# A change to a kernel

A Trainium2 kernel in raw Bass. Each change is traced through the code before it is run; then its result is given, and at the end why.

## The inputs

From the reference program:

~~~python
kernel_name = 'mk_gnn_ffn_d1_gnn_r8_961ee9'
~~~

The reference program's inputs, by name, type and shape:

~~~text
x: float32 [6250, 768]
src: int32 [100000]
dst: int32 [100000]
L0_gnn_W1: float32 [768, 768]
L0_gnn_b1: float32 [768]
L0_gnn_W2: float32 [768, 768]
L0_gnn_b2: float32 [768]
L0_ffn_phi: float32 [768, 32, 32]
L0_ffn_scale: float32 [1]
L0_ffn_w1: float32 [32, 768, 384]
L0_ffn_b1: float32 [32, 384]
L0_ffn_w2: float32 [32, 384, 768]
L0_ffn_b2: float32 [32, 768]
~~~

## The kernel

This version passes the check below. Parts that the changes do not touch are left out, as marked.

~~~python
from contextlib import ExitStack
import concourse.bass as bass
from concourse import mybir
F32 = mybir.dt.float32
F16 = mybir.dt.float16
I32 = mybir.dt.int32
ALU = mybir.AluOpType
ACT = mybir.ActivationFunctionType
AX_X = mybir.AxisListType.X
P = 128
N = 6250
D = 768
E = 100000
DC = D // P
NBR = (N + P - 1) // P
# ... lines 16 to 20 left out
CT = 17
CW = 18
NT = NBR * CT
ACCS = 4
# ... lines 25 to 30 left out
NS = 32
K = NX * NS
H = 384
HC = H // P
# ... lines 35 to 45 left out
def wait(eng, sem, value):
    if isinstance(value, int) and value <= 0:
        return
    eng.wait_ge(sem, value)
# ... lines 50 to 65 left out
class Chain:
    def __init__(self, eng, sem):
        self.eng, self.sem, self.n, self.base = eng, sem, 0, 0
    def at(self, base):
# ... lines 70 to 74 left out
def gnn_ffn(nc, x, src, dst, W1, b1, W2, b2, phi, scale, w1, eb1, w2, eb2, out):
# ... lines 76 to 84 left out
    with ExitStack() as top:
        def sb(name, shape, dt):
            return top.enter_context(nc.sbuf_tensor(name, shape, dt))
# ... lines 88 to 92 left out
        tab = sb("tab", [1, 4 * NBR], I32)
# ... lines 94 to 114 left out
        with ExitStack() as mid:
# ... lines 116 to 119 left out
            with ExitStack() as conv:
                def sbc(name, shape, dt):
                    return conv.enter_context(nc.sbuf_tensor(name, shape, dt))
                Ws = sbc("Ws", [P, 4 * DC * D], F16)
                brow1 = sbc("brow1", [P, D], F32)
                inv1 = sbc("inv1", [P, 1], F32)
                out2 = sbc("out2", [P, 1], F32)
# ... lines 127 to 132 left out
def prepare(nc, x, src, dst, src_pad, dst_pad, tab_dram, x_pad, acc, dloc, idx, tab, dinv, dinv_as,
            lnf, lnb, valid, ident16, iota_x, table1, W1, W2, w_in):
    with ExitStack() as ctx:
# ... lines 136 to 139 left out
        def sb(name, shape, dt):
            return ctx.enter_context(nc.sbuf_tensor(name, shape, dt))
        def ps(name, shape, dt):
            return ctx.enter_context(nc.psum_tensor(name, shape, dt))
        TR = 6
        WB = DC * K // D
# ... lines 146 to 151 left out
        ident32 = sb("ident32", [P, P], F32)
# ... lines 153 to 163 left out
        stage = arena[:, :].rearrange("p (s d) -> p s d", s=TR)
        ones16 = sb("ones16", [P, P], F16)
        zeros16 = sb("zeros16", [P, P], F16)
# ... lines 167 to 178 left out
        tiles = sb("tiles", [P, NBR], F32)
# ... lines 180 to 198 left out
        t_b = sb("t_b", [P, NBR], F32)
# ... lines 200 to 223 left out
        psC = ps("psC", [P, 512], F32)
# ... lines 225 to 239 left out
        rooted = sem("rooted")
# ... lines 241 to 268 left out
        with nc.Block() as block:
            @block.sync
            def _(sp):
# ... lines 272 to 297 left out
                for b in range(NBR):
# ... lines 299 to 301 left out
                    at = b - (WB + DC - 1)
                    if at >= 0 and at % 2 == 0 and at // 2 < 2 * DC:
                        half, c = divmod(at // 2, DC)
# ... lines 305 to 326 left out
            def _(act):
                for b in range(NBR):
# ... lines 329 to 331 left out
                    nc.scalar.activation(unused[:, b % 2, :], acc[:, b, :], ACT.Copy, accum_out=total[:, b:b + 1]).then_inc(totals, 1)
                act.wait_ge(totals, NBR)
                nc.scalar.activation(nmean[:, :], total[:, :], ACT.Copy, scale=-1.0 / D).then_inc(means, 1)
# ... lines 335 to 340 left out
                nc.scalar.activation(dinv[:, 0:NBR], deg[:, 0:NBR], ACT.Sqrt).then_inc(rooted, 1)
                act.wait_ge(var_ready, 1)
                nc.scalar.activation(rstd[:, :], rstd[:, :], ACT.Sqrt).then_inc(std_ready, 1)
                def normalise(b):
                    if b < NBR and by_scalar(b):
                        nc.scalar.activation(acc[:, b, :], acc[:, b, :], ACT.Identity, bias=lnb[:, b:b + 1], scale=lnf[:, b:b + 1]).then_inc(y_ready, 1)
# ... lines 347 to 350 left out
                for b in range(NBR):
# ... lines 352 to 356 left out
                    nc.scalar.activation(stage[:, b % TR, 0:D], acc[:, b, :], ACT.Copy).then_inc(row_hi, 1)
                    normalise(b + AHEAD)
            @block.tensor
            def _(pe):
                pe.wait_ge(consts, 5)
                pe.wait_ge(dst_f, 1)
                for q in range(QC):
                    mm = nc.tensor.transpose(psT[:, q * P:(q + 1) * P], work[:, q, :], ident32[:, :])
                mm.then_inc(dst_t, 1)
                nc.tensor.matmul(psD[:, 0:NBR], ident16[:, :], ones16[:, 0:NBR], start=True, stop=False, skip_group_check=True)
                def count(i):
                    for s in range(2):
# ... lines 369 to 371 left out
                        for t in range(HT):
                            mm = nc.tensor.matmul(psD[:, 0:NBR], oh_lo[:, s, :, t], oh_hi[:, s, :, t], start=False, stop=False, skip_group_check=True)
                        mm.then_inc(oh_used, 1)
                rounds(pe, nround, count)
                nc.tensor.matmul(psD[:, 0:NBR], zeros16[:, :], ones16[:, 0:NBR], start=False, stop=True, skip_group_check=True).then_inc(deg_done, 1)
                pe.wait_ge(deg_read, 2)
                nc.tensor.matmul(psC[:, 0:NBR], ones32[:, :], cnt[:, :], start=True, stop=True).then_inc(cnt_sum, 1)
# ... lines 379 to 381 left out
                for q in range(QC):
                    nc.tensor.transpose(psT[:, q * P:(q + 1) * P], work2[:, q, :], ident32[:, :])
                    mm = nc.tensor.transpose(psU[:, q * P:(q + 1) * P], work[:, q, :], ident32[:, :])
                mm.then_inc(tiles_t, 1)
            @block.vector
            def _(v):
# ... lines 388 to 392 left out
                v.memset(zeros16[:, :], 0.0).then_inc(consts, 1)
                v.memset(ones32[:, :], 1.0).then_inc(consts, 1)
                v.memset(ones_b[:, :], 1.0)
                v.memset(dloc[:, NT:NT + CW - CT], -1.0)
                v.memset(tab_i[:, :, 3:4], 0)
                v.wait_ge(iotas, 6)
                v.tensor_copy(iota_x[:, :, :], iota_j[:, :].unsqueeze(2).to_broadcast([P, P, CW])).then_inc(codes, 1)
                v.tensor_scalar(ident16[:, :], diff[:, :], 0.0, None, ALU.is_equal).then_inc(consts, 1)
                v.tensor_scalar(ident32[:, :], diff[:, :], 0.0, None, ALU.is_equal).then_inc(consts, 1)
# ... lines 402 to 414 left out
                def hot_nodes(i):
                    for s in range(2):
                        c = 2 * i + s
                        wait(v, oh_used, c - 1)
                        v.tensor_tensor(
                            oh_lo[:, s], iota_x[:, :, 0:HT],
                            lo16[:, bass.ds(c * HT, HT)].unsqueeze(1).to_broadcast([P, P, HT]), ALU.is_equal).then_inc(lo_ready, 1)
                        v.tensor_tensor(
                            oh_hi[:, s], iota_x[:, 0:NBR, 0:HT],
                            hi16[:, bass.ds(c * HT, HT)].unsqueeze(1).to_broadcast([P, NBR, HT]), ALU.is_equal).then_inc(hi_ready, 1)
# ... lines 425 to 430 left out
                link(v.tensor_tensor_scan(cum[:, :], ones_b[:, :], psC[:, 0:NBR], 0.0, ALU.mult, ALU.add))
                link(v.tensor_tensor(lead[:, :], cum[:, :], psC[:, 0:NBR], ALU.subtract))
                link(v.tensor_copy(int_b[:, :], lead[:, :]))
                link(v.tensor_scalar(int_b[:, :], int_b[:, :], 7, None, ALU.arith_shift_right))
                link(v.tensor_copy(ft[:, :], int_b[:, :]))
                link(v.tensor_scalar(cum[:, :], cum[:, :], -1.0, None, ALU.add))
                link(v.tensor_copy(int_b[:, :], cum[:, :]))
# ... lines 438 to 445 stand in the diff
                link(v.scalar_tensor_tensor(lack[:, :], over[:, :], -1.0, small[:, :], ALU.mult, ALU.mult))
                link(v.tensor_tensor(over[:, :], over[:, :], big[:, :], ALU.mult))
                for to, of in ((lack_s, lack), (over_s, over), (small_s, small), (big_s, big)):
                    link(v.tensor_tensor_scan(to[:, :], ones_b[:, :], of[:, :], 0.0, ALU.mult, ALU.add))
                link(v.tensor_tensor(lack_x[:, :], lack_s[:, :], lack[:, :], ALU.subtract))
                v.wait_ge(sq_ready, NBR)
                v.tensor_scalar(rstd[:, :], squares[:, :], 1.0 / D, EPS_LN, ALU.mult, ALU.add).then_inc(var_ready, 1)
                v.wait_ge(rooted, 1)
# ... lines 454 to 461 left out
                for q, row in enumerate((lack_x, over_s)):
                    v.tensor_tensor(pos_b[:, q, :], row[:, :], ident32[:, 0:NBR], ALU.mult).then_inc(placed, 1)
                link(v.scalar_tensor_tensor(t_b[:, :], small[:, :], FAR, over_s[:, :], ALU.mult, ALU.add))
                v.wait_ge(placed, 2)
                link(v.tensor_reduce(pos_of[:, :], pos_b, AX_X, ALU.add))
                link(v.tensor_scalar(cmp_b[:, 0, :], t_b[:, :], pos_of[:, 0:1], None, ALU.is_le))
                link(v.scalar_tensor_tensor(t_b[:, :], big[:, :], FAR, lack_x[:, :], ALU.mult, ALU.add))
                link(v.tensor_scalar(cmp_b[:, 1, :], t_b[:, :], pos_of[:, 1:2], None, ALU.is_lt))
# ... lines 470 to 472 left out
                for q in range(3):
                    v.tensor_scalar(diag_b[:, q, :], ident32[:, 0:NBR], found_b[:, q:q + 1], None, ALU.mult).then_inc(diag_r, 1)
# ... lines 475 to 482 left out
                link(v.scalar_tensor_tensor(own_b[:, :], own_b[:, :], float(CT), big[:, :], ALU.add, ALU.mult))
                link(v.tensor_tensor(t_b[:, :], tiles[:, :], small[:, :], ALU.mult))
                link(v.tensor_tensor(own_b[:, :], own_b[:, :], t_b[:, :], ALU.add))
                link(v.tensor_tensor(gave[:, :], tiles[:, :], own_b[:, :], ALU.subtract))
                link(v.tensor_tensor_scan(gave_s[:, :], ones_b[:, :], gave[:, :], 0.0, ALU.mult, ALU.add))
                link(v.tensor_tensor(gave_x[:, :], gave_s[:, :], gave[:, :], ALU.subtract))
                link(v.tensor_scalar(t_b[:, :], big_s[:, :], -1.0, None, ALU.add))
                link(v.tensor_copy(int_b[:, :], t_b[:, :]))
# ... lines 491 to 497 left out
                link(v.tensor_tensor(t_b[:, :], ft[:, :], gave[:, :], ALU.add))
                link(v.scalar_tensor_tensor(code_own[:, :], t_b[:, :], 8192.0, code_own[:, :], ALU.mult, ALU.add))
# ... lines 500 to 566 left out
                def low_halves(first, last):
                    for b in range(first, last):
# ... lines 569 to 574 left out
                        v.tensor_tensor(stage[:, b % TR, D:2 * D], acc[:, b, :], stage[:, b % TR, 0:D], ALU.subtract).then_inc(row_lo, 1)
# ... lines 576 to 613 left out
def own_sum(eng, tab, i):
    w = eng.value_load(tab[0:1, 4 * i + 1:4 * i + 2], min_val=0, max_val=255)
    return eng.snap(w >> 6).with_bounds(min_val=0, max_val=ACCS - 1)
def donor_sum(eng, tab, i):
    return eng.value_load(tab[0:1, 4 * i + 2:4 * i + 3], min_val=0, max_val=ACCS - 1)
def pieces(mem, sizes):
    at = 0
    for n in sizes:
        yield mem[:, at:at + n]
        at += n
def first_layer(nc, table, table2, w_in, b1, b2, phi, scale, Ws, brow, brow2, inv, out2, idx, dloc, tab, dinv, dinv_as, dinv_s2,
                dinv_g, phi_h, phi_l, scl, phi_f, phi_mem, ident16, iota_x, rows_mem, sums_mem, misc_mem):
    with ExitStack() as ctx:
        sems = phase_semaphores(nc, ctx)
# ... lines 628 to 630 left out
        def sb(name, shape, dt):
            return ctx.enter_context(nc.sbuf_tensor("a_" + name, shape, dt))
        acc, own, pick, tmp, v2, h2 = pieces(sums_mem, (ACCS * D, 2 * D, P * CW, D, D, D))
        acc = acc.rearrange("p (a d) -> p a d", a=ACCS)
        own = own.bitcast(F16).rearrange("p (s d) -> p s d", s=2)
        pick = pick.bitcast(F16).rearrange("p (s n t) -> p s n t", s=2, t=CW)
        v2 = v2.bitcast(F16).rearrange("p (h d) -> p h d", h=2)
        h2 = h2.bitcast(F16).rearrange("p (h d) -> p h d", h=2)
        ring = rows_mem[:, :].rearrange("p (t d) -> p t d", t=CT)
        W1s = tuple(p.rearrange("p (c d) -> p c d", c=DC) for p in pieces(Ws, (DC * D, DC * D)))
        W2s = tuple(p.rearrange("p (c d) -> p c d", c=DC) for p in pieces(Ws[:, 2 * DC * D:], (DC * D, DC * D)))
        Wf1 = phi_f[:, :, :].rearrange("p c k -> p (c k)")[:, 0:DC * D]
        Wf2 = phi_mem[:, 0:2 * DC * D].bitcast(F32)
        sqw = Ws[:, 2 * DC * D:].bitcast(F32)
        norm, sq0, sq1 = pieces(phi_mem[:, :].bitcast(F32), (K, K, K))
        sq = (sq0, sq1)
        SQ_AT = 4
        NORM_AT = SQ_AT + DC + 2
        RECIP_AT = NORM_AT + 1
# ... lines 650 to 653 left out
        zeros = sb("zeros", [P, 1], F32)
        ones32 = sb("ones32", [P, P], F32)
        f1 = sb("f1", [P, 1], F32)
        ident32 = sb("ident32", [P, P], F32)
# ... lines 658 to 660 left out
        mx = sb("mx", [P, 2], F32)
# ... lines 662 to 666 left out
        sc1 = sb("sc1", [P, 1], F32)
        sc2 = sb("sc2", [P, 1], F32)
        sh = sb("sh", [P, 1], F32)
        st = sb("st", [P, 1], F32)
        invh = sb("invh", [P, 1], F32)
        invt = sb("invt", [P, 1], F32)
        base = sb("base", [P, D], F32)
# ... lines 674 to 682 stand in the diff
        (cleared, picked, consumed, based, owned, evicted, zeroed, wiped, v_hi, v_lo, v_turned, vt_hi, vt_lo, prod1, biased, h_hi, h_f, h_lo, h_turned,
         ht_hi, ht_lo, prod2, t_hi, t_lo) = (sem(n) for n in (
             "cleared", "picked", "consumed", "based", "owned", "evicted", "zeroed", "wiped", "v_hi", "v_lo", "v_turned", "vt_hi", "vt_lo", "prod1", "biased",
             "h_hi", "h_f", "h_lo", "h_turned", "ht_hi", "ht_lo", "prod2", "t_hi", "t_lo"))
        w1_in, w2_in = w_in
        (b_in, p_in, ones, f1_r, bsq_r, sq2_r, col_part, f1_sum, col_sum, maxed, allmax, scaled, hi1, hi2, lo1, lo2,
         bound_r, bound_s, out_r, sqp_r, sqp_sum, normed, rooted, unit, hip, lop, f1_read, mx_turned, top_r, dve) = (sem(n) for n in (
             "b_in", "p_in", "ones", "f1_r", "bsq_r", "sq2_r", "col_part", "f1_sum", "col_sum", "maxed", "allmax", "scaled",
             "hi1", "hi2", "lo1", "lo2", "bound_r", "bound_s", "out_r", "sqp_r", "sqp_sum", "normed", "rooted", "unit", "hip", "lop", "f1_read", "mx_turned", "top_r", "dve"))
        ps_s = ps_t[:, :, :].rearrange("p h n -> p (h n)").bitcast(F32)
        def flat(ap):
            return ap[:, :, :].rearrange("p c n -> p (c n)")
        def acc_rows(a):
            return acc[:, bass.ds(a, 1), :].rearrange("p o d -> p (o d)")
        with nc.Block() as block:
            @block.sync
            def _(sp):
                for i in range(NBR + 3):
                    if i < NBR:
                        b = own_block(sp, tab, i)
                        wait(sp, based, 2 * (i - 1))
                        sp.dma_start(own[:, i % 2, :], table[bass.ds(b * P, P), :]).then_inc(self_in[i % 2], 16)
                    if i == 0:
                        sp.dma_start(brow[:, :], b1.rearrange("(o d) -> o d", o=1).to_broadcast([P, D])).then_inc(b_in, 16)
                    if i == SQ_AT - 1:
                        sp.wait_ge(lo1, 1)
                        sp.dma_start(phi_f[:, :, :], phi.rearrange("(c p) e s -> p c (e s)", p=P)).then_inc(p_in, 16)
                        sp.dma_start(scl[:, :], scale.rearrange("(o d) -> o d", o=1).to_broadcast([P, 1])).then_inc(p_in, 16)
                        sp.dma_start(brow2[:, :], b2.rearrange("(o d) -> o d", o=1).to_broadcast([P, D])).then_inc(p_in, 16)
                    j = i - 3
                    if j >= 0:
                        b = own_block(sp, tab, j)
                        sp.wait_ge(t_hi, j + 1)
                        sp.wait_ge(t_lo, j + 1)
                        sp.dma_start(table2[bass.ds(b * P, P), :], stage[:, j % 2, :]).then_inc(stored[j % 2], 16)
                sp.wait_ge(stored[0], 16 * ((NBR + 1) // 2))
                sp.wait_ge(stored[1], 16 * (NBR // 2))
            @block.gpsimd
            def _(pool):
                for k in range(NT):
                    t = k % CT
                    wait(pool, consumed, k - CT + 1)
                    pool.indirect_dma_start(out=ring[:, t, :], out_offset=None, in_=table,
# ... lines 726 to 734 stand in the diff
                        if c == 0:
                            act.wait_ge(p_in, 48)
                            act.wait_ge(lo2, 1)
                        wait(act, sqp_sum, c - 2)
                        nc.scalar.activation(norm if c == 0 else sq[c % 2], phi_f[:, c, :], ACT.Square).then_inc(sqp_r, 1)
                    c = i - HIGH_AT
                    if 0 <= c < DC:
# ... lines 742 to 748 stand in the diff
                nc.scalar.activation(u[:, :], brow[:, :], ACT.Square, accum_out=bsq[:, :]).then_inc(bsq_r, 1)
                act.wait_ge(w2_in, 16 * DC)
                act.wait_ge(f1_r, 1)
# ... lines 752 to 765 stand in the diff
                        if i == 0:
                            act.wait_ge(col_part, 1)
                            nc.scalar.activation(flat(W2s[0]), Wf2, ACT.Copy, scale=sc2[:, 0:1]).then_inc(hi2, 1)
                            act.wait_ge(bound_r, 1)
                            nc.scalar.activation(top2[:, :], top2[:, :], ACT.Sqrt).then_inc(bound_s, 1)
                    j = i - 1
                    if j >= 0:
                        act.wait_ge(prod2, j + 1)
# ... lines 774 to 780 stand in the diff
                    if i < NBR:
# ... lines 782 to 787 stand in the diff
                        nc.scalar.activation(h2[:, 0, :], u[:, :], ACT.Relu, scale=dinv_s2[:, bass.ds(b, 1)]).then_inc(h_hi, 1)
                        act.wait_ge(h_turned, i + 1)
                        act.wait_ge(prod1, i + 1)
                        nc.scalar.activation(vT[:, 0, :], ps_t[:, 0, 0:D], ACT.Copy).then_inc(ht_hi, 1)
            @block.vector
            def _(v):
                def choose(i):
                    v.tensor_tensor(pick[:, i % 2], iota_x[:, :, :],
                                    dloc[:, i * CT:i * CT + CW].unsqueeze(1).to_broadcast([P, P, CW]), ALU.is_equal).then_inc(picked, 1)
                link = Chain(v, dve)
                def weight_maxima():
                    v.wait_ge(w1_in, 16 * DC)
                    v.tensor_reduce(mx[:, 0:1], Wf1, AX_X, ALU.max, apply_absolute_value=True).then_inc(maxed, 1)
                    v.wait_ge(w2_in, 16 * DC)
                    v.tensor_reduce(mx[:, 1:2], Wf2, AX_X, ALU.max, apply_absolute_value=True).then_inc(maxed, 1)
                def weight_scales():
                    v.wait_ge(b_in, 16)
                    link(v.tensor_reduce(bm[:, :], brow[:, :], AX_X, ALU.max, apply_absolute_value=True))
                    v.wait_ge(mx_turned, 1)
                    link(v.tensor_reduce(top[:, :], ps_o[0:2, 0:P], AX_X, ALU.max))
                    v.tensor_scalar(top_d[:, :], ident32[0:2, 0:2], top[:, 0:1], None, ALU.mult).then_inc(top_r, 1)
                    v.wait_ge(allmax, 1)
                    link(v.tensor_copy(wm[:, :], ps_o[:, 512:514]))
                    link(v.scalar_tensor_tensor(bm[:, :], wm[:, 0:1], float(D), bm[:, :], ALU.mult, ALU.add))
                    power_scale(nc, v, link, wm[:, 0:1], pw[:, :], sc1[:, :], inv[:, :], TOP)
                    power_scale(nc, v, link, wm[:, 1:2], pw[:, :], sc2[:, :], out2[:, :], TOP)
# ... lines 814 to 817 left out
                def column_sums():
                    v.wait_ge(sq2_r, 1)
                    v.wait_ge(bsq_r, 1)
                    half = 3 * D
                    link(v.tensor_tensor(sqw[:, 0:half], sqw[:, 0:half], sqw[:, half:2 * half], ALU.add))
                    link(v.tensor_tensor(u[:, :], sqw[:, 0:D], sqw[:, D:2 * D], ALU.add))
                    v.tensor_tensor(u[:, :], u[:, :], sqw[:, 2 * D:3 * D], ALU.add).then_inc(col_part, 1)
                def weight_halves():
                    v.wait_ge(hi1, 1)
                    v.scalar_tensor_tensor(flat(W1s[1]), Wf1, sc1[:, 0:1], flat(W1s[0]), ALU.mult, ALU.subtract).then_inc(lo1, 1)
                    v.wait_ge(f1_sum, 1)
                    v.tensor_scalar(top2[:, :], ps_s[:, 0:1], 1.001 * D, None, ALU.mult).then_inc(f1_read, 1)
                    v.wait_ge(f1_read, 1)
                    link(v.tensor_tensor(top2[:, :], top2[:, :], bsq[:, :], ALU.add))
                    v.wait_ge(col_sum, 1)
                    link(v.tensor_reduce(col[:, :], ps_o[:, 0:D], AX_X, ALU.max))
                    link(v.scalar_tensor_tensor(top2[:, :], top2[:, :], 2.0, col[:, :], ALU.mult, ALU.mult))
                    v.nop().then_inc(bound_r, 1)
                def out_scales():
                    v.wait_ge(bound_s, 1)
                    power_scale(nc, v, link, top2[:, :], pw[:, :], st[:, :], invt[:, :], TOP)
                    link(v.tensor_tensor(out2[:, :], out2[:, :], invh[:, :], ALU.mult))
                    link(v.tensor_tensor(out2[:, :], out2[:, :], st[:, :], ALU.mult))
                    link(v.tensor_scalar(dinv_g[:, :], dinv[:, :], invt[:, 0:1], None, ALU.mult))
                    v.nop().then_inc(out_r, 1)
                def phi_parts(i):
# ... lines 844 to 848 left out
                    if i == NORM_AT:
                        v.wait_ge(rooted, 1)
# ... lines 851 to 856 left out
                    c = i - UNIT_AT
                    if 0 <= c < DC:
                        v.tensor_tensor(phi_f[:, c, :], phi_f[:, c, :], norm, ALU.mult).then_inc(unit, 1)
                    c = i - HIGH_AT - 1
                    if 0 <= c < DC:
                        v.wait_ge(unit, DC)
# ... lines 863 to 868 stand in the diff
                weight_maxima()
                v.memset(acc[:, :, :], 0.0).then_inc(cleared, 1)
# ... lines 871 to 884 stand in the diff
                column_sums()
                for i in range(NBR + 1):
                    if i < NBR:
                        b = own_block(v, tab, i)
                        to = donor_sum(v, tab, i)
                        v.wait_ge(consumed, CT * (i + 1))
                        wait(v, v_hi, i)
# ... lines 892 to 898 stand in the diff
                        if i == 0:
# ... lines 900 to 919 stand in the diff
                            v.scalar_tensor_tensor(flat(W2s[1]), Wf2, sc2[:, 0:1], flat(W2s[0]), ALU.mult, ALU.subtract).then_inc(lo2, 1)
                        v.wait_ge(prod1, i + 1)
                        wait(v, h_lo, i)
                        v.scalar_tensor_tensor(u[:, :], ps_o[:, 0:D], inv[:, 0:1], brow[:, :], ALU.mult, ALU.add).then_inc(biased, 1)
                        v.wait_ge(biased, i + 1)
                        v.tensor_scalar(tmp[:, :], u[:, :], dinv_s2[:, bass.ds(b, 1)], 0.0, ALU.mult, ALU.max).then_inc(h_f, 1)
                        v.wait_ge(h_f, i + 1)
                        v.wait_ge(h_hi, i + 1)
                        v.tensor_tensor(h2[:, 1, :], tmp[:, :], h2[:, 0, :], ALU.subtract).then_inc(h_lo, 1)
                        v.wait_ge(h_turned, i + 1)
# ... lines 930 to 940 stand in the diff
                    for half in range(2):
# ... lines 942 to 1018 stand in the diff
                 rows_mem, sums_mem, misc_mem, w1, w2, w1_first, w2_place, w1_in, w2_in):
    with ExitStack() as ctx:
        sems = phase_semaphores(nc, ctx)
        def sem(name):
            sems.append(nc.alloc_semaphore("m_" + name))
            return sems[-1]
        def sb(name, shape, dt):
            return ctx.enter_context(nc.sbuf_tensor("m_" + name, shape, dt))
        RING = 14
        XN = 6
        DW = 4
# ... lines 1030 to 1033 left out
        acc, own, pick, tmp, xb = pieces(sums_mem, (ACCS * D, 2 * D, P * CW, D, 2 * D))
        acc = acc.rearrange("p (a d) -> p a d", a=ACCS)
        own = own.bitcast(F16).rearrange("p (s d) -> p s d", s=2)
        pick = pick.bitcast(F16).rearrange("p (s n t) -> p s n t", s=2, t=CW)
        xb = xb.rearrange("p (s d) -> p s d", s=2)
        ring = rows_mem[:, 0:RING * 2 * D].rearrange("p (t d) -> p t d", t=RING)
        zeros = sb("zeros", [P, 1], F32)
        base = sb("base", [P, D], F32)
        xn = sb("xn", [P, XN, 2, D], F16)
        xT = sb("xT", [P, 2, D], F16)
        lg, dwf, cst = pieces(misc_mem, (K, K, K))
        cst = cst.bitcast(F16)
        dw = sb("dw", [P, DW, 2, K], F16)
# ... lines 1047 to 1057 left out
        part = ctx.enter_context(nc.psum_tensor("m_part", [P, 3 * 512], F32))
        ps_t = ctx.enter_context(nc.psum_tensor("m_ps_t", [P, 1024], F16))
        ps_l = ctx.enter_context(nc.psum_tensor("m_ps_l", [P, K], F32))
        ps_s = ctx.enter_context(nc.psum_tensor("m_ps_s", [P, 2, 512], F32))
# ... lines 1062 to 1066 left out
        (cleared, picked, consumed, based, evicted, zeroed, wiped, scaled_u, x2_r, stats, var_r, rooted, coef, xn_hi, xn_f, xn_lo, hi_turned, lo_turned,
         xt_hi, xt_lo, logits, lg_r, maxed, shifted, expd, cexp, zs, dwf_r, dw_hi, dw_lo, rz_r, cw_hi, cw_lo, unit_r, added) = (sem(n) for n in (
             "cleared", "picked", "consumed", "based", "evicted", "zeroed", "wiped", "scaled_u", "x2_r", "stats", "var_r", "rooted", "coef", "xn_hi", "xn_f",
             "xn_lo", "hi_turned", "lo_turned", "xt_hi", "xt_lo", "logits", "lg_r", "maxed", "shifted", "expd", "cexp", "zs", "dwf_r", "dw_hi",
             "dw_lo", "rz_r", "cw_hi", "cw_lo", "unit_r", "added"))
        dve = sem("dve")
        OWN = ((0, 0, 512), (1024, 512, D))
        DON = ((512, 0, 512), (1280, 512, D))
        def acc_rows(a):
            return acc[:, bass.ds(a, 1), :].rearrange("p o d -> p (o d)")
# ... lines 1077 to 1092 left out
        with nc.Block() as block:
            @block.sync
            def _(sp):
                for i in range(NBR + 3):
                    if i < NBR:
                        b = own_block(sp, tab, i)
                        wait(sp, based, 2 * (i - 1))
                        sp.dma_start(own[:, i % 2, :], table[bass.ds(b * P, P), :]).then_inc(self_in[i % 2], 16)
                    j = i - 2
                    if 0 <= j < NBR:
                        b2 = own_block(sp, tab, j)
                        sp.wait_ge(x2_r, j + 1)
                        sp.dma_start(x2_dram[bass.ds(b2 * P, P), :], xb[:, j % 2, :]).then_inc(x2_out[j % 2], 16)
                    if i < NBR:
                        wait(sp, xn_f, i - 1)
                        wait(sp, x2_out[i % 2], 16 * (i // 2))
                        sp.dma_start(xb[:, i % 2, :], x_pad[bass.ds(b * P, P), :]).then_inc(x_in[i % 2], 16)
# ... lines 1110 to 1114 left out
                    if 0 <= k < NBR:
# ... lines 1116 to 1118 left out
                        sp.dma_start(cw_dram[bass.ds(b3 * P, P), :], cst[:, :]).then_inc(cw_out, 16)
                sp.wait_ge(x2_out[0], 16 * ((NBR + 1) // 2))
                sp.wait_ge(x2_out[1], 16 * (NBR // 2))
                sp.wait_ge(evicted, 2 * NBR)
                sp.wait_ge(zeroed, NBR)
# ... lines 1124 to 1137 left out
            def _(act):
                def wipe():
                    nc.scalar.activation(part[:, :], zeros[:, :].to_broadcast([P, 3 * 512]), ACT.Copy).then_inc(wiped, 1)
# ... lines 1141 to 1179 left out
            def _(v):
                link = Chain(v, dve)
                def choose(i):
                    v.tensor_tensor(pick[:, i % 2], iota_x[:, :, :],
                                    dloc[:, i * CT:i * CT + CW].unsqueeze(1).to_broadcast([P, P, CW]), ALU.is_equal).then_inc(picked, 1)
# ... lines 1185 to 1211 left out
                for i in range(1, last):
                    j, k = i - 1, i - 2
                    if 0 <= j < NBR:
                        b = own_block(v, tab, j)
                        to = donor_sum(v, tab, j)
# ... lines 1217 to 1219 left out
                        theirs = acc_rows(to)
# ... lines 1221 to 1291 left out
            def _(pe):
                for i in range(last):
                    j, k = i - 1, i - 2
                    def steps(first, stop):
                        if i >= NBR:
                            return
                        for t in range(first, stop):
                            n = CT * i + t
                            pe.wait_ge(gathered[n % RING], 16 * (n // RING + 1))
                            bit = pe.snap((w >> t) & 1)
                            to = (pe.snap(bit << 9), pe.snap(bit << 8))
                            for half in range(2):
                                for (at, f, e), off in zip(OWN, to):
                                    mm = nc.tensor.matmul(part[:, bass.ds(off + at, e - f)], pick[:, i % 2, :, t],
                                                          ring[:, n % RING, half * D + f:half * D + e],
                                                          start=False, stop=(t == CT - 1 and half == 1), skip_group_check=True)
                            mm.then_inc(consumed, 1)
                    def unit(n):
# ... lines 1310 to 1316 left out
                        for q in bins:
                            for xh, dh in ((0, 0), (0, 1), (1, 0)):
                                mm = nc.tensor.matmul(ps_s[:, u % 2, :], spread(xn[:, q % XN, xh, :], DC)[:, c, :], dw[:, q % DW, dh, a:a + 512],
# ... lines 1320 to 1323 left out
                    if 0 <= k < NBR:
# ... lines 1325 to 1327 left out
                        for c in range(DC):
                            for half, ph in ((0, phi_h), (0, phi_l), (1, phi_h)):
                                for a in (0, 512):
                                    mm = nc.tensor.matmul(ps_l[:, a:a + 512], xT[:, half, c * P:(c + 1) * P], ph[:, c, a:a + 512],
# ... lines 1332 to 1342 left out
                    if 0 <= j < NBR:
                        pe.wait_ge(xn_hi, j + 1)
                        wait(pe, xt_lo, j)
                        for c in range(DC):
                            mm = nc.tensor.transpose(ps_t[:, c * P:(c + 1) * P], xn[:, j % XN, 0, c * P:(c + 1) * P], ident16[:, :])
# ... lines 1348 to 1350 left out
                    if 0 <= j < NBR:
                        pe.wait_ge(xn_lo, j + 1)
                        pe.wait_ge(xt_hi, j + 1)
                        for c in range(DC):
                            mm = nc.tensor.transpose(ps_t[:, c * P:(c + 1) * P], xn[:, j % XN, 1, c * P:(c + 1) * P], ident16[:, :])
# ... lines 1356 to 1360 left out
def mixture(nc, w1, eb1, w2, eb2, slots, cw_dram, part_dram, x2_dram, ident16, out, rows_mem, w1_first, w1_second, w2s, w1_head, w2_head, iota_x, idx):
    with ExitStack() as ctx:
# ... lines 1363 to 1366 left out
        def sb(name, shape, dt):
            return ctx.enter_context(nc.sbuf_tensor("e_" + name, shape, dt))
        NG = NX // G
        HG = NG // 2
        HK = KC // 2
        RT = 4 + DC
# ... lines 1373 to 1392 left out
        ident32 = sb("ident32", [P, P], F32)
# ... lines 1394 to 1397 left out
        mx = sb("mx", [P, 2], F32)
# ... lines 1399 to 1405 left out
        ps_h = ctx.enter_context(nc.psum_tensor("e_ph", [P, 512], F32))
        ps_g = ctx.enter_context(nc.psum_tensor("e_pg", [P, 512], F32))
        ps_e = ctx.enter_context(nc.psum_tensor("e_pe", [P, 1024], F32))
        ps_o = ctx.enter_context(nc.psum_tensor("e_po", [P, 2, 1024], F32))
# ... lines 1410 to 1471 left out
        with nc.Block() as block:
            @block.sync
            def _(sp):
# ... lines 1475 to 1483 left out
                def turned_weights(k):
# ... lines 1485 to 1488 left out
                    for half in range(2):
                        at = half * K + h * HK * P
# ... lines 1491 to 1514 left out
            def _(pool):
# ... lines 1516 to 1523 left out
                for g in range(HG + 1, NG):
                    at = next(k for k, e in up_at.items() if e == g)
# ... lines 1526 to 1574 left out
            def _(v):
# ... lines 1576 to 1593 left out
                def scale(half):
# ... lines 1595 to 1639 left out
            def _(pe):
                def up_product(g):
# ... lines 1642 to 1644 left out
                    for c in range(DC):
                        for q in range(G):
                            mm = nc.tensor.matmul(ps_h[NS * q:NS * (q + 1), 0:H], slots[:, c, g * P + NS * q:g * P + NS * (q + 1)], w1s[g % 2][:, q, c, :],
                                                  start=(c == 0), stop=(c == DC - 1))
                    mm.then_inc(up, 1)
                def turn(g):
                    pe.wait_ge(ident_r, 1)
                    pe.wait_ge(act_r, g + 1)
                    wait(pe, back, g)
                    for c in range(HC):
                        mm = nc.tensor.transpose(ps_g[:, c * P:(c + 1) * P], spread(hb[:, :], HC)[:, c, :], ident32[:, :])
                    mm.then_inc(turned, 1)
                def down_product(g):
# ... lines 1658 to 1661 left out
                    for c in range(HC):
                        for a, e in ((0, 512), (512, D)):
                            for q in range(G):
                                mm = nc.tensor.matmul(ps_e[NS * q:NS * (q + 1), a:e], hT[:, c * P + NS * q:c * P + NS * (q + 1)], w2s[:, q, c, a:e],
                                                      start=(c == 0), stop=(c == HC - 1))
                    mm.then_inc(down, 1)
                def product(k):
                    h = units[k][1]
                    pe.wait_ge(cw_in[k % RT], 32 * (k // RT + 1))
                    free_product(pe, k - 2)
                    for c in range(HK):
                        pe.wait_ge(e_hi, HK * h + c + 1)
                        pe.wait_ge(e_lo, HK * h + c + 1)
                        for half, ee in ((0, eh), (0, el), (1, eh)):
                            for a, e in ((0, 512), (512, D)):
                                mm = nc.tensor.matmul(ps_o[:, k % 2, a:e], cT[k % RT][:, half * HK + c, :], ee[:, HK * h + c, a:e],
                                                      start=(c == 0 and half == 0 and ee is eh), stop=(c == HK - 1 and half == 1))
                    mm.then_inc(prod, 1)
# ... lines 1680 to 1708 left out
~~~

## The check

Each version is built for the chip and then run in the instruction-level simulator with its race detector on. The run must end, and the outputs must be finite and agree with the reference within bounds. A version can fail by a data race, a semaphore race, a deadlock, NaN or inf, wrong values, a read of memory that it has not written, or a refusal by the build. The simulator fills memory that was never written with NaN and refuses most reads of bytes that still belong to an earlier tile. The race detector takes semaphore waits and drains, with what follows from them, as order. Queue order serves between TensorE's matmuls and transposes, except in the row-tile case below; on another engine it does not order a compute instruction's write after an earlier compute instruction's read, whatever the distance. It also counts as data races, when nothing orders them, two engines on one PSUM bank and 32-partition quadrant, reads included; two matmuls from different row tiles of one tiling mode into one bank and quadrant; and two Pool instructions in which different Q7 cores both read or both write the same 16 partitions, the cores being counted from each operand's start partition. A wait on an engine's compute instruction covers its earlier compute instructions. Most reads of SBUF or PSUM bytes last written under another tensor's name are refused, padding included.

## Change 1, to the kernel above

~~~diff
--- before.py
+++ after.py
@@ -438,8 +438,7 @@
                 link(v.tensor_scalar(int_b[:, :], int_b[:, :], 7, None, ALU.arith_shift_right))
                 link(v.tensor_copy(tiles[:, :], int_b[:, :]))
                 link(v.tensor_tensor(tiles[:, :], tiles[:, :], ft[:, :], ALU.subtract))
-                link(v.tensor_scalar(t_b[:, :], psC[:, 0:NBR], 0.5, None, ALU.is_gt))
-                link(v.scalar_tensor_tensor(tiles[:, :], tiles[:, :], 1.0, t_b[:, :], ALU.add, ALU.mult))
+                link(v.tensor_scalar(tiles[:, :], tiles[:, :], 1.0, 1.0, ALU.add, ALU.max))
                 link(v.tensor_scalar(big[:, :], tiles[:, :], float(CT), None, ALU.is_gt))
                 link(v.tensor_scalar(small[:, :], tiles[:, :], float(CT), None, ALU.is_le))
                 link(v.tensor_scalar(over[:, :], tiles[:, :], -float(CT), None, ALU.add))
@@ -674,9 +673,15 @@
         vT, u, stage = pieces(misc_mem, (D, D, 2 * D))
         vT = vT.bitcast(F16).rearrange("p (h d) -> p h d", h=2)
         stage = stage.bitcast(F16).rearrange("p (s d) -> p s d", s=2)
-        part = ctx.enter_context(nc.psum_tensor("a_part", [P, 2 * 1024], F32))
+        zeros16 = sb("zeros16", [P, P], F16)
+        part = ctx.enter_context(nc.psum_tensor("a_part", [P, 3 * 512], F32))
         ps_t = ctx.enter_context(nc.psum_tensor("a_ps_t", [P, 2, 1024], F16))
-        ps_o = ctx.enter_context(nc.psum_tensor("a_ps_o", [P, 1024], F32))
+        ps_both = ctx.enter_context(nc.psum_tensor("a_ps_o", [P, 3 * 512], F32))
+        ps_o, ps_q = ps_both[:, 0:2 * D - 512], ps_both[:, D:2 * D]
+        PIECES1 = ((0, 512), (512, D))
+        PIECES2 = ((0, 1024 - D), (1024 - D, D))
+        OWN = ((0, 0, 512), (512, 512, D))
+        DON = ((1024, 0, 512), (D, 512, D))
         gathered = [sem(f"gathered{t}") for t in range(CT)]
         self_in = [sem(f"self{s}") for s in range(2)]
         stored = [sem(f"stored{s}") for s in range(2)]
@@ -726,9 +731,10 @@
                                             in_offset=bass.IndirectOffsetOnAxis(ap=idx[:, k:k + 1], axis=0)).then_inc(gathered[t], 16)
             @block.scalar
             def _(act):
-                def wipe():
-                    for at in (0, 1024):
-                        nc.scalar.activation(part[:, at:at + D], zeros[:, :].to_broadcast([P, D]), ACT.Copy).then_inc(wiped, 1)
+                def clear_own_sum(i):
+                    a = own_sum(act, tab, i)
+                    act.wait_ge(based, 2 * i + 1)
+                    nc.scalar.activation(acc_rows(a), zeros[:, :].to_broadcast([P, D]), ACT.Copy).then_inc(zeroed, 1)
                 def phi_parts(i):
                     c = i - SQ_AT
                     if 0 <= c < DC:
@@ -742,7 +748,7 @@
                         act.wait_ge(unit, DC)
                         nc.scalar.activation(phi_h[:, c, :], phi_f[:, c, :], ACT.Copy, scale=US).then_inc(hip, 1)
                 act.wait_ge(cleared, 1)
-                wipe()
+                nc.scalar.activation(part[:, :], zeros[:, :].to_broadcast([P, 3 * 512]), ACT.Copy).then_inc(wiped, 1)
                 act.wait_ge(w1_in, 16 * DC)
                 nc.scalar.activation(sqw, Wf1, ACT.Square, accum_out=f1[:, :]).then_inc(f1_r, 1)
                 act.wait_ge(b_in, 16)
@@ -752,14 +758,10 @@
                 nc.scalar.activation(sqw, Wf2, ACT.Square).then_inc(sq2_r, 1)
                 act.wait_ge(scaled, 1)
                 nc.scalar.activation(flat(W1s[0]), Wf1, ACT.Copy, scale=sc1[:, 0:1]).then_inc(hi1, 1)
+                clear_own_sum(0)
                 for i in range(NBR + 1):
                     if i < NBR:
                         b = own_block(act, tab, i)
-                        a = own_sum(act, tab, i)
-                        act.wait_ge(based, 2 * i + 1)
-                        nc.scalar.activation(acc_rows(a), zeros[:, :].to_broadcast([P, D]), ACT.Copy).then_inc(zeroed, 1)
-                        act.wait_ge(evicted, i + 1)
-                        wipe()
                         act.wait_ge(owned, i + 1)
                         wait(act, v_turned, i)
                         nc.scalar.activation(v2[:, 0, :], tmp[:, :], ACT.Copy, scale=dinv_as[:, bass.ds(b, 1)]).then_inc(v_hi, 1)
@@ -774,7 +776,7 @@
                         if j == 0:
                             act.wait_ge(out_r, 1)
                         wait(act, stored[j % 2], 16 * (j // 2))
-                        nc.scalar.activation(stage[:, j % 2, 0:D], ps_o[:, 0:D], ACT.Copy, scale=out2[:, 0:1]).then_inc(t_hi, 1)
+                        nc.scalar.activation(stage[:, j % 2, 0:D], ps_q, ACT.Copy, scale=out2[:, 0:1]).then_inc(t_hi, 1)
                     if i == NORM_AT - 1:
                         act.wait_ge(normed, 1)
                         nc.scalar.activation(norm, ps_s[:, 0:K], ACT.Sqrt).then_inc(rooted, 1)
@@ -782,6 +784,8 @@
                         act.wait_ge(v_turned, i + 1)
                         wait(act, prod2, i)
                         nc.scalar.activation(vT[:, 0, :], ps_t[:, 0, 0:D], ACT.Copy).then_inc(vt_hi, 1)
+                        if i + 1 < NBR:
+                            clear_own_sum(i + 1)
                         phi_parts(i)
                         act.wait_ge(biased, i + 1)
                         wait(act, h_turned, i)
@@ -863,6 +867,7 @@
                         v.wait_ge(hip, c + 1)
                         v.scalar_tensor_tensor(phi_l[:, c, :], phi_f[:, c, :], US, phi_h[:, c, :], ALU.mult, ALU.subtract).then_inc(lop, 1)
                 v.memset(zeros[:, :], 0.0).then_inc(cleared, 1)
+                v.memset(zeros16[:, :], 0.0).then_inc(ones, 1)
                 choose(0)
                 v.memset(ones32[:, :], 1.0).then_inc(ones, 1)
                 v.tensor_copy(ident32[:, :], ident16[:, :]).then_inc(ones, 1)
@@ -871,14 +876,14 @@
                 choose(1)
                 def add_own_rows(i):
                     a = own_sum(v, tab, i)
-                    wait(v, evicted, i)
+                    wait(v, evicted, 2 * i)
                     wait(v, zeroed, i)
                     wait(v, owned, i)
                     v.wait_ge(self_in[i % 2], 16 * (i // 2 + 1))
                     v.tensor_tensor(base[:, :], acc_rows(a), own[:, i % 2, 0:D], ALU.add).then_inc(based, 1)
                     v.wait_ge(based, 2 * i + 1)
                     v.tensor_tensor(base[:, :], base[:, :], own[:, i % 2, D:2 * D], ALU.add).then_inc(based, 1)
-                v.wait_ge(ones, 2)
+                v.wait_ge(ones, 3)
                 weight_scales()
                 v.wait_ge(cleared, 2)
                 add_own_rows(0)
@@ -892,7 +897,9 @@
                         v.wait_ge(based, 2 * i + 2)
                         v.tensor_tensor(tmp[:, :], part[:, 0:D], base[:, :], ALU.add).then_inc(owned, 1)
                         v.wait_ge(zeroed, i + 1)
-                        v.tensor_tensor(acc_rows(to), acc_rows(to), part[:, 1024:1024 + D], ALU.add).then_inc(evicted, 1)
+                        theirs = acc_rows(to)
+                        for at, f, e in DON:
+                            v.tensor_tensor(theirs[:, f:e], theirs[:, f:e], part[:, at:at + e - f], ALU.add).then_inc(evicted, 1)
                         v.wait_ge(v_hi, i + 1)
                         wait(v, v_turned, i)
                         v.scalar_tensor_tensor(v2[:, 1, :], tmp[:, :], dinv_as[:, bass.ds(b, 1)], v2[:, 0, :], ALU.mult, ALU.subtract).then_inc(v_lo, 1)
@@ -900,20 +907,21 @@
                             weight_halves()
                         if i == 1:
                             out_scales()
+                    if i + 2 < NBR:
+                        choose(i + 2)
+                    if i < NBR:
+                        v.wait_ge(v_turned, i + 1)
+                        wait(v, prod2, i)
+                        v.tensor_copy(vT[:, 1, :], ps_t[:, 1, 0:D]).then_inc(vt_lo, 1)
                     j = i - 1
                     if j >= 0:
                         v.wait_ge(prod2, j + 1)
                         v.wait_ge(t_hi, j + 1)
-                        v.scalar_tensor_tensor(stage[:, j % 2, D:2 * D], ps_o[:, 0:D], out2[:, 0:1], stage[:, j % 2, 0:D],
+                        v.scalar_tensor_tensor(stage[:, j % 2, D:2 * D], ps_q, out2[:, 0:1], stage[:, j % 2, 0:D],
                                                ALU.mult, ALU.subtract).then_inc(t_lo, 1)
-                    if i + 2 < NBR:
-                        choose(i + 2)
                     if i + 1 < NBR:
                         add_own_rows(i + 1)
                     if i < NBR:
-                        v.wait_ge(v_turned, i + 1)
-                        wait(v, prod2, i)
-                        v.tensor_copy(vT[:, 1, :], ps_t[:, 1, 0:D]).then_inc(vt_lo, 1)
                         phi_parts(i)
                         if i == 0:
                             v.wait_ge(hi2, 1)
@@ -930,11 +938,11 @@
                         v.tensor_copy(vT[:, 1, :], ps_t[:, 1, 0:D]).then_inc(ht_lo, 1)
             @block.tensor
             def _(pe):
-                def product(Ws):
+                def product(to, pieces_of, Ws):
                     for c in range(DC):
                         for half, Wp in ((0, Ws[0]), (0, Ws[1]), (1, Ws[0])):
-                            for a, z in ((0, 512), (512, D)):
-                                mm = nc.tensor.matmul(ps_o[:, a:z], vT[:, half, c * P:(c + 1) * P], Wp[:, c, a:z],
+                            for a, z in pieces_of:
+                                mm = nc.tensor.matmul(to[:, a:z], vT[:, half, c * P:(c + 1) * P], Wp[:, c, a:z],
                                                       start=(c == 0 and half == 0 and Wp is Ws[0]), stop=(c == DC - 1 and half == 1))
                     return mm
                 def turn(rows):
@@ -942,77 +950,96 @@
                         for c in range(DC):
                             mm = nc.tensor.transpose(ps_t[:, half, c * P:(c + 1) * P], rows[:, half, c * P:(c + 1) * P], ident16[:, :])
                     return mm
+                def turn_sums(j):
+                    pe.wait_ge(v_hi, j + 1)
+                    pe.wait_ge(v_lo, j + 1)
+                    wait(pe, ht_hi, j)
+                    wait(pe, ht_lo, j)
+                    turn(v2).then_inc(v_turned, 1)
                 for i in range(NBR + 2):
+                    j = i - 1
+                    has_rows = 0 <= j < NBR
+                    late = i in (1, NORM_AT)
+                    first, second, third = (5, 9, 14) if late else (0, 4, 12)
                     def steps(first, last):
                         if i >= NBR:
                             return
                         for t in range(first, last):
                             pe.wait_ge(gathered[t], 16 * (i + 1))
-                            to = pe.snap(((w >> t) & 1) << 10)
-                            for half in range(2):
-                                for a, z in ((0, 512), (512, D)):
-                                    mm = nc.tensor.matmul(part[:, bass.ds(to + a, z - a)], pick[:, i % 2, :, t], ring[:, t, half * D + a:half * D + z],
-                                                          start=False, stop=(t == CT - 1 and half == 1), skip_group_check=True)
+                            if t == 0:
+                                nc.tensor.matmul(part[:, 1024:1024 + P], pick[:, i % 2, :, 0], zeros16[:, :],
+                                                 start=True, stop=False, skip_group_check=True)
+                                for half in range(2):
+                                    for at, f, e in OWN:
+                                        mm = nc.tensor.matmul(part[:, at:at + e - f], pick[:, i % 2, :, 0], ring[:, 0, half * D + f:half * D + e],
+                                                              start=(half == 0), stop=False, skip_group_check=True)
+                            else:
+                                bit = pe.snap((w >> t) & 1)
+                                to = (pe.snap(bit << 10), pe.snap(bit << 8))
+                                for half in range(2):
+                                    for (at, f, e), off in zip(OWN, to):
+                                        mm = nc.tensor.matmul(part[:, bass.ds(off + at, e - f)], pick[:, i % 2, :, t],
+                                                              ring[:, t, half * D + f:half * D + e],
+                                                              start=False, stop=(t == CT - 1 and half == 1), skip_group_check=True)
                             mm.then_inc(consumed, 1)
                     if i < NBR:
                         w = pe.value_load(tab[0:1, 4 * i:4 * i + 1], min_val=0, max_val=2 ** CT)
                     if i >= 2:
                         pe.wait_ge(ht_hi, i - 1)
                         pe.wait_ge(ht_lo, i - 1)
-                        pe.wait_ge(biased, i - 1)
+                        wait(pe, t_hi, i - 2)
+                        wait(pe, t_lo, i - 2)
                         if i == 2:
                             pe.wait_ge(lo2, 1)
-                        product(W2s).then_inc(prod2, 1)
+                        product(ps_q, PIECES2, W2s).then_inc(prod2, 1)
                     if i == NORM_AT:
                         pe.wait_ge(sqp_sum, DC - 1)
                         for at in (0, 512):
                             mm = nc.tensor.matmul(ps_s[:, at:at + 512], ones32[:, :], norm[:, at:at + 512], start=True, stop=True)
                         mm.then_inc(normed, 1)
+                    if has_rows and not late:
+                        turn_sums(j)
                     if i < NBR:
-                        pe.wait_ge(wiped, 2 * i + 2)
+                        if i == 0:
+                            pe.wait_ge(wiped, 1)
+                            pe.wait_ge(ones, 3)
+                        wait(pe, owned, i)
+                        wait(pe, evicted, 2 * i)
                         pe.wait_ge(picked, i + 1)
-                    steps(0, 5)
-                    if i == 0:
-                        pe.wait_ge(ones, 2)
-                        pe.wait_ge(maxed, 2)
-                        nc.tensor.transpose(ps_o[0:2, 0:P], mx[:, :], ident32[:, :]).then_inc(mx_turned, 1)
+                    steps(0, first)
                     if i == 1:
-                        pe.wait_ge(ones, 2)
                         pe.wait_ge(f1_r, 1)
                         nc.tensor.matmul(ps_s[:, 0:1], ones32[:, :], f1[:, :], start=True, stop=True).then_inc(f1_sum, 1)
                         pe.wait_ge(col_part, 1)
-                        for a, z in ((0, 512), (512, D)):
+                        for a, z in PIECES1:
                             mm = nc.tensor.matmul(ps_o[:, a:z], ones32[:, :], u[:, a:z], start=True, stop=True)
                         mm.then_inc(col_sum, 1)
-                    if 0 <= i - 1 < NBR:
-                        pe.wait_ge(v_hi, i)
-                        pe.wait_ge(v_lo, i)
-                        wait(pe, ht_hi, i - 1)
-                        wait(pe, ht_lo, i - 1)
+                        pe.wait_ge(f1_read, 1)
+                    if i == NORM_AT:
+                        pe.wait_ge(rooted, 1)
+                    if has_rows and late:
+                        turn_sums(j)
+                    steps(first, second)
+                    if i == 0:
+                        pe.wait_ge(maxed, 2)
+                        nc.tensor.transpose(ps_o[0:2, 0:P], mx[:, :], ident32[:, :]).then_inc(mx_turned, 1)
+                    if has_rows:
+                        pe.wait_ge(vt_hi, i)
+                        pe.wait_ge(vt_lo, i)
+                        wait(pe, biased, i - 1)
                         if i == 1:
-                            pe.wait_ge(f1_read, 1)
-                        if i == NORM_AT:
-                            pe.wait_ge(rooted, 1)
-                        turn(v2).then_inc(v_turned, 1)
-                    steps(5, 9)
+                            pe.wait_ge(lo1, 1)
+                            pe.wait_ge(bound_r, 1)
+                        product(ps_o, PIECES1, W1s).then_inc(prod1, 1)
+                    steps(second, third)
                     if i == 0:
                         pe.wait_ge(top_r, 1)
                         nc.tensor.matmul(ps_o[:, 512:514], ones32[0:2, :], top_d[:, :], start=True, stop=True).then_inc(allmax, 1)
-                    if 0 <= i - 1 < NBR:
-                        pe.wait_ge(vt_hi, i)
-                        pe.wait_ge(vt_lo, i)
-                        wait(pe, t_hi, i - 1)
-                        wait(pe, t_lo, i - 1)
-                        if i == 1:
-                            pe.wait_ge(lo1, 1)
-                            pe.wait_ge(bound_r, 1)
-                        product(W1s).then_inc(prod1, 1)
-                    steps(9, 14)
-                    if 0 <= i - 1 < NBR:
+                    if has_rows:
                         pe.wait_ge(h_hi, i)
                         pe.wait_ge(h_lo, i)
                         turn(h2).then_inc(h_turned, 1)
-                    steps(14, CT)
+                    steps(third, CT)
 def spread(rows, n):
     return rows.rearrange("p (d c) -> p c d", c=n)
 def second_layer(nc, table, idx, dloc, tab, dinv_g, brow, valid, phi_h, phi_l, scl, slots, ident16, iota_x, x_pad, x2_dram, cw_dram,
~~~

### Trace

1. The diff, hunk by hunk.
 - prepare: `tiles` becomes max(tiles+1, 1), so `t_b` is no longer written there.
 - first_layer allocation: adds `zeros16`. `part` goes from 4 banks to 3. `ps_both` takes 3 banks, with views `ps_o` (columns 0:1024) and `ps_q` (columns 768:1536). Adds PIECES1/2 and OWN/DON.
 - scalar: the per-block `wipe` goes, one initial wipe stays, and `clear_own_sum` moves after `vt_hi`. `t_hi` reads `ps_q`.
 - vector: `ones` counts to 3, there are two `evicted` per block, `vt_lo` moves ahead of `t_lo`, and `t_lo` reads `ps_q`.
 - tensor: `product` takes a target, t == 0 uses start flags, and the waits and tile steps are reordered.

2. PSUM space and layout. `part` is 1536 fp32 = 3 banks, `ps_t` is 2·1024·2 B = 4096 B = 2 banks, and `ps_both` is 3 banks, so 8 in all.
 - OWN is bank 0 plus columns 512:768 of bank 1.
 - With bit 1, `bit << 10` gives 1024 and `bit << 8` gives 512+256 = 768, which matches DON.
 - `ps_o[:, 0:512]` is bank A and `ps_o[:, 512:768]` is in bank B.
 - `ps_q` piece (0,256) is `ps_both` 768:1024, also in bank B. Piece (256,768) is 1024:1536, bank C.
 - No matmul crosses a bank.
 - The two products therefore share bank B.

3. `zeros16` and `ones`. `v.memset(zeros16...)`, `ones32` and `ident32` each add 1, giving 3. PE waits `ones` 3 before block 0, so `zeros16` is written before its first read. It costs 256 B per partition, and it is F16 against an F16 `pick`. This closes.

4. Does anything overwrite `part` while it is being read? At block i PE waits `owned` i and `evicted` 2i, and the vector engine makes one `owned` and two `evicted` per block. For i=1 these are 1 and 2, after both DON reads. Closed by `wait(pe, evicted, 2 * i)`.

5. Startup, for deadlock.
 - PE at i=0 runs tiles 0–3, then `mx_turned`, tiles 4–11, `allmax`, and tiles 12–16.
 - The vector engine's `weight_scales` needs those two PE results. Neither depends on the block finishing.
 - ACT's `clear_own_sum(0)` needs `based` 1, which follows `scaled` on the vector engine.
 - At PE i=1, `owned` 1 and `evicted` 2 come before `weight_halves`, which then needs `f1_sum` and `col_sum`. PE gives both after tiles 0–4.
 - `turn_sums(0)` then needs `v_hi` 1 and `v_lo` 1, already made.
 - `vt_hi` and `vt_lo` follow, then `prod1`.
 - ACT's `clear_own_sum(1)` needs `based` 3, which the vector engine makes after `vt_lo` with no need of `biased`.
 - No cycle appears.

6. Accumulators. `clear_own_sum(i+1)` on ACT waits `based` 2i+3, after the vector engine's read of acc. The vector engine waits `zeroed` before its next acc write. Closed.

7. Who guards bank B between product W2 and the bias read? PE at trip i writes `ps_q` for block i−2 after `pe.wait_ge(ht_lo, i - 1)`. On the vector engine `ht_lo` i−1 comes after `biased` i−1, the read of `ps_o[:, 0:D]`. So dropping the explicit `biased` wait there is covered.

8. Who guards bank B between the `ps_q` reads and product W1? Take PE trip i=2.
 - It issues product W2 for block 0, making `prod2` 1, then `turn_sums(1)`, tiles 0–3, and then
 `pe.wait_ge(vt_hi, i)`, `pe.wait_ge(vt_lo, i)`, `wait(pe, biased, i - 1)` with values 2, 2, 1.
 - Then `product(ps_o, PIECES1, W1s)` writes `ps_o[:, 512:768]` in bank B.
 - The readers of block 0's W2 result are ACT `t_hi` 1 and vector `t_lo` 1.
 - On ACT, trip 1 runs the `j` part (`t_hi` 1) and then `vt_hi` 2, so the wait on `vt_hi` 2 covers that read.
 - On the vector engine, trip 1 now runs `choose(3)`, then `vt_lo` 2, and only then the `j` part: `v.wait_ge(prod2, 1)`, `v.wait_ge(t_hi, 1)`, and `t_lo` 1 reading `ps_q`. The wait on `vt_lo` 2 therefore does not cover `t_lo` 1.

9. Does another PE wait before that W1 product cover `t_lo` 1?
 - `biased` 1 is from vector trip 0.
 - `owned` 2, `evicted` 4 and `v_lo` 2 are from trip 1, all before `t_lo`.
 - `picked` 3 is `choose(2)`, in trip 0.
 - `gathered` depends on the Pool queue, which waits only on `consumed` from PE.
 - `wait(pe, t_lo, i - 2)` is 0 at i=2, a no-op. At i=3 it asks for 1, one block late for this purpose.
 - `h_lo` 2 follows `t_lo` 1, but PE waits for it only after the W1 product.
 - The removed pair `wait(pe, t_hi, i - 1)`, `wait(pe, t_lo, i - 1)` before W1 ordered this.

10. Is it ordered the other way, `t_lo` before W1 by data? `t_lo` 1 waits `prod2` 1, earlier on PE than W1, and `t_hi` 1. `prod1` 2 is waited by the vector engine only later. So the vector read of 768:1024 and PE's write of 512:768 are unordered.
 - They share bank B and all four quadrants. The Trainium skill's PSUM page states that engines must be kept apart by bank × quadrant, disjoint columns included.
 - The pair repeats at a middle trip: at i=20, `vt_lo` 20 precedes `t_lo` 19.
 - At i=49 (the last W1), `vt_lo` 49 precedes `t_lo` 48 likewise.

11. Donor columns. At t == 0, `start=True` clears the bits of banks 1 and 2 of `part`, but data changes only in 1024:1152 and the OWN columns. The PSUM page says bits, not data, are cleared. A block with no donor tile leaves 768:1024 and 1152:1536 with the previous block's donor sums, and `theirs` adds them again.
 - Whether such a block's `to` names a live accumulator is set in prepare lines left out, so wrong values are possible but not settled. They would show only at the output comparison.

12. Weighing. The bank B conflict between product W1 and `t_lo` exists from PE trip 2 and no printed wait orders it, so the race detector should meet it during the run. The stale donor sums of step 11 are a second, later and less certain fault. No deadlock or build refusal was found. The forecast is a data race on the PSUM bank shared by `ps_o` and `ps_q`.

Verdict before the run: it fails with a data race (chance of passing: 5 in 100).

### Result

The version failed with a data race.

~~~text
PsumBankConflict: PSUM bank conflict (core 0): PE WRITE(a_ps_o) and the earlier DVE READ(a_ps_o) both use PSUM bank 6, partitions 0-31, and nothing orders them: the earlier instruction is DVE instruction #382 and engine PE is only synchronized with DVE instructions through #381.
Prior Instruction I-9561 : DVE TensorScalarPtr wait:S[a_t_hi]>=1 out=[dt.float16@xs_set+28416:[[75264, 128], [1, 768]]] in=[dt.float32@a_ps_o_set+768:[[1536, 128], [1, 768]], dt.float32@out2_set:[[1, 128], [1, 1]], dt.float16@xs_set+27648:[[75264, 128], [1, 768]]] op0=AluOpType.mult reverse0=False op1=AluOpType.subtract reverse1=False apply_transpose=False is_tensor_scalar_addr=False is_scalar_tensor_tensor=True is_tensor_tensor_scan=False negate_second_output=False  update:S[a_t_lo]++1
Current Instruction I-14995 :  PE Matmult out=[dt.float32@a_ps_o_set+512:[[1536, 128], [1, 256]]] in=[dt.float16@Ws_set+512:[[18432, 128], [1, 256]], dt.float16@xs_set+24576:[[75264, 128], [1, 128]]] start_tensor_calc=True stop_tensor_calc=False tile_size=(128, 128) tile_position=(0, 0) 
~~~

## Trying a fix

Steps 8 to 10 found this fault. The earlier DVE instruction #382 reads `a_ps_o` from column 768 and adds to `a_t_lo`; #381 is the `vt_lo` copy that PE's wait reaches. The PE matmul at column 512 is the first product's second piece, in the same bank 6.

~~~diff
--- before.py
+++ after.py
@@ -1027,4 +1027,5 @@
                         pe.wait_ge(vt_hi, i)
                         pe.wait_ge(vt_lo, i)
+                        wait(pe, t_lo, i - 1)
                         wait(pe, biased, i - 1)
                         if i == 1:
~~~

Before W1 at PE trip i, `t_lo` i-1 now orders the last `ps_q` read; `t_hi` precedes it. The vector engine makes that count after `vt_lo` i, from `prod2` i-1 and `t_hi` i-1, both independent of this W1, so no cycle appears. At i=1 the wait is empty, and no space is added. The remaining risk is step 11: stale donor columns could give wrong values if an idle block's `to` is live. Chance of passing: 80 in 100.

The patched version passed the check.

The pass confirms that the wait on `t_lo` closes the reported pair and that no deadlock follows; the patched version was not run on a chip. It cures the fault: every W1 write to bank B now comes after the `t_lo` read. The 0:512 piece of W1 lies in another bank and waits too, but in the loop as written only its first matmul comes before the first write to bank B. The pass does not prove step 11's donor columns right for other inputs.

## Why change 1 failed

The rule is the checker's and the PSUM page's: two engines must be ordered per bank and quadrant, disjoint columns included. In the kernel before the change, `t_lo` preceded `vt_lo` on the vector engine, and W1 waited `t_lo` of the preceding block.

On a chip, the PSUM page says overlapping accesses raise `PSUM_COLLISION` and spoil the read; whether these two overlap there was not run.

The trace in hindsight. Steps 8 to 10 decided it, and their recount holds: there are 49 blocks, with `vt_lo` 20 against `t_lo` 19 at trip 20, and 49 against 48 at the last W1.

Step 11 rested on left-out lines of prepare. The patched version keeps the same `part` code, so its pass means that any stale donor sums did no damage that the check saw on this input; other inputs were not run. Step 5's absence of deadlock agrees with that pass, in which one more wait stands before W1.

To carry over. When a change packs two matmul results into one PSUM bank or moves a signalling vector instruction ahead of a PSUM read, check that any two accesses by different engines to one bank and quadrant, reads included, are still ordered, directly or through other waits, even for disjoint columns. A wait that covered a PSUM read only because the read stood before the signalling instruction no longer covers it after such a move.
